# A change to a kernel

A Trainium2 kernel in raw Bass for eight cores. Each change is traced through the code before it is run; then its result is given, and at the end why.

## The inputs

From the reference program:

~~~python
kernel_name = 'mk_adaln_d1_jaxref_2048_075c8a'
~~~

The reference program's inputs, by name, type and shape, before any split over the cores:

~~~text
L0_attn_x: float32 [4, 2048, 2048]
L0_attn_wq: float32 [2048, 2048]
L0_attn_wk: float32 [2048, 2048]
L0_attn_wv: float32 [2048, 2048]
L0_attn_wo: float32 [2048, 2048]
L0_ffn_w1: float32 [8192, 2048]
L0_ffn_w2: float32 [8192, 2048]
L0_ffn_w3: float32 [2048, 8192]
L0_c: float32 [4, 2048]
L0_wmod: float32 [2048, 12288]
~~~

## The kernel

This version passes the check below. Parts that the changes do not touch are left out, as marked.

~~~python
import math
from contextlib import ExitStack
import numpy as np
import concourse.bass as bass
import concourse.mybir as mybir
from concourse.bass_utils import run_bass_kernel_spmd
F32 = mybir.dt.float32
BF16 = mybir.dt.bfloat16
AF = mybir.ActivationFunctionType
ALU = mybir.AluOpType
AX = mybir.AxisListType
B, T, D, NH, HD = 4, 2048, 2048, 16, 128
DFF = 8192
NKC = D // 128
NFC = DFF // 128
OWN = 1024
NTT = OWN // 128
SCALE_S = 1.0 / math.sqrt(HD)
MAGIC = 12582912.0
MODV = (2, 4, 3, 5)
TWO_PI = 2.0 * math.pi
CW1 = float(np.float32(TWO_PI))
# ... lines 23 to 25 left out
PI_HALF = float(np.float32(math.pi / 2))
PI_HALF_LO = float(np.float64(math.pi / 2) - np.float64(np.float32(math.pi / 2)))
PI_F = float(np.float32(math.pi))
NU = NH * NTT
def unit_items(u):
    h, i = u // 8, u % 8
    if h < 12:
        g = h // 4 + 1
        p = [("K", h + 1, t) for t in range(4)] + [("Q", h + 1, t) for t in range(2)]
        p += [("V", g, 4 * (h % 4) + t) for t in range(4)]
        place = {0: (0, 1), 1: ("a", 2), 2: (3, "m0"), 3: ("a", 4),
                 4: (5, 6), 5: ("a", 7), 6: (8, "m1"), 7: ("a", 9)}[i]
    elif h < 15:
        p = [("K", h + 1, t) for t in range(4)] + [("Q", h + 1, t) for t in range(2)]
        place = {0: (0, None), 1: ("a", 1), 2: (2, "m0"), 3: ("a", None),
                 4: (3, None), 5: ("a", 4), 6: (5, "m1"), 7: ("a", None)}[i]
    else:
        p = []
        place = {0: (None, None), 1: ("a", None), 2: ("m0", None), 3: ("a", None),
                 4: (None, None), 5: ("a", None), 6: ("m1", None), 7: ("a", None)}[i]
    out = []
    for w in place:
        if w is None or (w == "a" and u < 3):
            out.append(None)
        elif w == "a":
            out.append(("AV", (u - 3) // 2, 0))
        elif w == "m0" or w == "m1":
            out.append(("M", 2 * h + (w == "m1"), 0))
        else:
            out.append(p[w])
    return out
ITEMS = []
for tg in range(4):
    ITEMS += [("V", 0, 4 * tg + t) for t in range(4)]
    ITEMS.append(("K", 0, tg))
    if tg < 2:
        ITEMS.append(("Q", 0, tg))
for u in range(NU):
    ITEMS += [it for it in unit_items(u) if it]
ITEMS.append(("AV", 63, 0))
INDEX = {it: n for n, it in enumerate(ITEMS)}
FREED = []
for n, it in enumerate(ITEMS):
    FREED.append((FREED[n - 2] if n >= 2 else 0) + (2 if it[0] in "KQ" else 1))
DONE = {it: n + 1 for it, n in INDEX.items()}
ROPE_ORDER = [n for n, it in enumerate(ITEMS) if it[0] in "KQ"]
ROPED = {ITEMS[n]: m for m, n in enumerate(ROPE_ORDER)}
PIECES = [("k", 0), ("q", 0)]
# ... lines 74 to 77 left out
PIECE = {pc: n for n, pc in enumerate(PIECES)}
def piece_done(n):
    kind, i = PIECES[n]
    return DONE[{"k": ("K", i, 3), "q": ("Q", i, 1), "m": ("M", i // 2, 0)}[kind]]
def build(nc):
    x_d = nc.dram_tensor("x", [T, D], F32, kind="ExternalInput").ap()
    cvec_d = nc.dram_tensor("cvec", [128, NKC], F32, kind="ExternalInput").ap()
    pos_d = nc.dram_tensor("pos", [1, T], F32, kind="ExternalInput").ap()
    wmc_d = nc.dram_tensor("wmc", [8, 128, NKC, 512], F32, kind="ExternalInput").ap()
    wmr_d = nc.dram_tensor("wmr", [D, 4 * D], F32, kind="ExternalInput").ap()
    wq_d = nc.dram_tensor("wq", [NH, 128, NKC, 128], F32, kind="ExternalInput").ap()
    wk_d = nc.dram_tensor("wk", [NH, 128, NKC, 128], F32, kind="ExternalInput").ap()
    wv_d = nc.dram_tensor("wv", [4, 128, NKC, 512], F32, kind="ExternalInput").ap()
    wo_d = nc.dram_tensor("wo", [4, 128, NKC, 512], F32, kind="ExternalInput").ap()
    w1_d = nc.dram_tensor("w1", [NFC, 128, NKC * 128], F32, kind="ExternalInput").ap()
    w2_d = nc.dram_tensor("w2", [NFC, 128, NKC * 128], F32, kind="ExternalInput").ap()
    w3_d = nc.dram_tensor("w3", [4 * 16, 128, 4 * 512], F32, kind="ExternalInput").ap()
    out_d = nc.dram_tensor("out", [OWN, D], F32, kind="ExternalOutput").ap()
    y_d = nc.dram_tensor("yspill", [NH, 128, OWN], BF16, kind="Internal").ap()
    x2_d = nc.dram_tensor("x2spill", [OWN, D], F32, kind="Internal").ap()
    row_d = nc.dram_tensor("modrow", [4, D], F32, kind="Internal").ap()
# ... lines 99 to 103 left out
    def sb(name, shape, dtype, kb):
        return nc.alloc_sbuf_tensor_at(name, shape, dtype, offset=base + int(kb * 1024)).ap()
# ... lines 106 to 114 left out
    cst = sb("cst", [128, 4], F32, 4.09375)
    st = sb("st", [128, 24], F32, 4.125)
    mv = sb("mv", [128, 4], F32, 4.25)
# ... lines 118 to 122 left out
    tk = sb("tk", [128, 16], F32, 4.4375)
# ... lines 124 to 141 left out
    modt = sb("modt", [128, 512], F32, 204)
    mring = sb("mring", [128, 4 * NKC * 512], BF16, 5)
    xrg = sb("xrg", [128, 4 * 2048], F32, 149)
    xh03 = sb("xh03", [128, 4 * 2048], BF16, 97)
    xh45 = sb("xh45", [128, 2 * 2048], BF16, 181)
    ra = sb("ra", [64, 1024], F32, 81)
    rn = sb("rn", [64, 1024], F32, 85)
    rr = sb("rr", [64, 1024], F32, 89)
    rp = sb("rp", [64, 1024], F32, 93)
    ysb = sb("ysb", [128, NH * OWN], BF16, 5)
    wob = [sb("wo0", [128, NKC * 512], BF16, 113), sb("wo1", [128, NKC * 512], BF16, 81),
           sb("wo2", [128, NKC * 512], BF16, 37), sb("wo3", [128, NKC * 512], BF16, 53)]
# ... lines 154 to 177 left out
    PA = nc.alloc_psum_tensor("PA", [128, 2048], F32).ap()
    PB = nc.alloc_psum_tensor("PB", [128, 1024], F32).ap()
    PC = nc.alloc_psum_tensor("PC", [128, 1024], F32).ap()
    stack = ExitStack()
    def sem(name):
        return stack.enter_context(nc.semaphore(name))
    def sems(name, n):
        return [sem("%s%d" % (name, i)) for i in range(n)]
    ld_small, x_ld, mod_ld = sem("ld_small"), sems("x_ld", 4), sems("mod_ld", 4)
# ... lines 187 to 190 left out
    w_ld, x2_ld, out_st = sems("w_ld", 4), sems("x2_ld", 8), sems("out_st", 8)
    v_const, v_rope, v_hl, v_ca = sem("v_const"), sem("v_rope"), sem("v_hl"), sem("v_ca")
    v_bn, v_ag, v_rs, v_xh, v_ln = sem("v_bn"), sem("v_ag"), sem("v_rs"), sem("v_xh"), sem("v_ln")
    g_free = sems("g_free", 2)
    v_rot, v_max, v_bias, v_gate = sem("v_rot"), sem("v_max"), sem("v_bias"), sem("v_gate")
    v_rec, v_norm, v_tc, v_row = sem("v_rec"), sem("v_norm"), sem("v_tc"), sem("v_row")
    v_ws, v_ev, v_x2, v_bn2, v_ag2 = sem("v_ws"), sem("v_ev"), sem("v_x2"), sem("v_bn2"), sem("v_ag2")
# ... lines 198 to 201 left out
    a_rope, a_silu, a_std, a_ln, a_exp = (
        sem("a_rope"), sem("a_silu"), sem("a_std"), sem("a_ln"), sem("a_exp"))
# ... lines 204 to 208 left out
    pe_mod, pe_ln, pe_g, pe_s, pe_t = (
        sem("pe_mod"), sem("pe_ln"), sem("pe_g"), sem("pe_s"), sem("pe_t"))
# ... lines 211 to 213 left out
    def part(t, i, n):
        return t[:, i * n:(i + 1) * n]
    G = [part(PC, 0, 512), part(PC, 1, 512)]
    TB = [part(PB, 0, 512).bitcast(BF16), part(PB, 1, 512).bitcast(BF16)]
    LNB = [part(PA, i, 512).bitcast(BF16) for i in range(4)] + TB
    xh = [part(xh03, i, 2048) for i in range(4)] + [part(xh45, i, 2048) for i in range(2)]
# ... lines 220 to 223 left out
    ACC = [part(PA, i, 512) for i in range(4)] + [part(PB, i, 512) for i in range(2)] + G
# ... lines 225 to 228 left out
    LAST_PROJ = DONE[("Q", 15, 1)]
    mxt, amx, ainv, s3, dd, ms, rs3, m3 = [part(tok8, i, 8) for i in range(8)]
    def freed_for(items):
        need = [0, 0]
        for it in items:
            n = INDEX[it]
            need[n % 2] = max(need[n % 2], FREED[n])
        return need
    def chunk(n):
        return flat[n // 128][(n % 128) * 131072:(n % 128 + 1) * 131072].rearrange(
            "(p n) -> p n", p=128)
    def ring_of(tau, hf):
        return 3 * tau + hf if tau < 128 else 384 + 2 * (tau - 128) + hf
    def sync_program(e):
        e.dma_start(out=cvec[:, 0:NKC], in_=cvec_d[:, :]).then_inc(ld_small, 16)
        e.dma_start(out=tab[:, 0:3], in_=fr_d[:, :]).then_inc(ld_small, 16)
        e.dma_start(out=idf[:, :], in_=eye_d[:, :]).then_inc(ld_small, 16)
        e.dma_start(out=rp[:, :],
                    in_=pos_d[0:1, 0:1024].broadcast_to((64, 1024))).then_inc(ld_small, 16)
        for t in range(4):
            e.dma_start(out=part(xrg, t, 2048),
                        in_=x_d[t * 128:(t + 1) * 128, :]).then_inc(x_ld[t], 16)
        e.wait_ge(v_rope, 12)
        e.dma_start(out=rp[:, :],
                    in_=pos_d[0:1, 1024:2048].broadcast_to((64, 1024))).then_inc(ld_small, 16)
        for t in range(4, 16):
            e.wait_ge(v_xh, t - 3)
            e.dma_start(out=part(xrg, t % 4, 2048),
                        in_=x_d[t * 128:(t + 1) * 128, :]).then_inc(x_ld[t % 4], 16)
        def load_abs(n):
            e.dma_start(out=part(absr, n % 4, 1024), in_=chunk(n)).then_inc(abs_ld[n % 4], 16)
        e.wait_ge(v_xh, 16)
        e.wait_ge(pe_ln, 32)
        for n in range(4):
            load_abs(n)
        for u in range(NU):
# ... lines 265 to 280 left out
            if u == 122:
                e.wait_ge(v_norm, 121)
                e.wait_ge(row_st, 64 * 3)
                e.dma_start(out=gab[:, :],
                            in_=row_d[0:1, :].broadcast_to((128, D))).then_inc(ga_ld, 16)
                e.wait_ge(pe_g, LAST_PROJ)
                e.wait_ge(y_st[0], 16 * 30)
# ... lines 288 to 292 left out
        e.wait_ge(a_abs, 256)
        e.dma_start(out=cbb[:, :], in_=row_d[1:2, :].broadcast_to((128, D))).then_inc(cs_ld, 16)
        e.dma_start(out=sbb[:, :], in_=row_d[2:3, :].broadcast_to((128, D))).then_inc(cs_ld, 16)
        e.dma_start(out=part(xres, 1, 2048), in_=x_d[128:256, :]).then_inc(xr_ld[1], 16)
        for tt in range(NTT):
# ... lines 298 to 305 left out
        def slot_free(n):
            m = n - 4
            if m < 0:
                e.wait_ge(v_cb, 8)
                e.wait_ge(p_sb, 8)
            elif m < 384 and m % 3 == 2:
                e.wait_ge(a_abs, 256 + m // 3 + 1)
            elif m < 384:
                e.wait_ge(v_t, 2 * (m // 3) + m % 3 + 1)
            else:
                e.wait_ge(v_t, 256 + m - 384 + 1)
        def load_tile(tau):
            src = (w1_d, w2_d)[tau % 2][tau // 2] if tau < 128 else w3_d[tau - 128]
            for hf in range(2):
                n = ring_of(tau, hf)
                slot_free(n)
                e.dma_start(out=part(wld, n % 4, 1024),
                            in_=part(src, hf, 1024)).then_inc(w_ld[n % 4], 16)
            if tau < 128:
                n = 3 * tau + 2
                slot_free(n)
                e.dma_start(out=part(wld, n % 4, 1024),
                            in_=chunk(256 + tau)).then_inc(w_ld[n % 4], 16)
# ... lines 329 to 331 left out
        e.wait_ge(row_st, 64 * 4)
        e.dma_start(out=gbb[:, :], in_=row_d[3:4, :].broadcast_to((128, D))).then_inc(gb_ld, 16)
        def load_x2(m):
            dgq, tt = m // 8, m % 8
            e.dma_start(out=xo[tt][:, :],
                        in_=x2_d[tt * 128:(tt + 1) * 128, dgq * 512:(dgq + 1) * 512]).then_inc(
                x2_ld[tt], 16)
        def store_out(m):
            dgq, tt = m // 8, m % 8
            e.wait_ge(v_out, m + 1)
            e.dma_start(out=out_d[tt * 128:(tt + 1) * 128, dgq * 512:(dgq + 1) * 512],
                        in_=xo[tt][:, :]).then_inc(out_st[tt], 16)
# ... lines 344 to 359 left out
        for tt in range(8):
            e.wait_ge(out_st[tt], 16 * 4)
    def gpsimd_program(e):
        for m in range(8):
            if m >= 4:
                e.wait_ge(pe_mod, m - 3)
            e.dma_start(out=part(mring, m % 4, NKC * 512),
                        in_=wmc_d[m].rearrange("p k n -> p (k n)")).then_inc(mod_ld[m % 4], 16)
        def load_piece(n):
            kind, i = PIECES[n]
            if n >= 5:
                e.wait_ge(pe_g, piece_done(n - 5))
            if kind == "m":
                v, kc = MODV[i // 16] - 2, i % 16
                src = wmr_d[kc * 128:(kc + 1) * 128, v * D:(v + 1) * D]
            else:
                src = (wk_d if kind == "k" else wq_d)[i].rearrange("p k n -> p (k n)")
            e.dma_start(out=part(wrg, n % 5, 2048), in_=src).then_inc(wr_ld[n % 5], 16)
        def load_wv(g):
            if g:
                e.wait_ge(pe_g, DONE[("V", g - 1, 15)])
            e.dma_start(out=wvb[:, :], in_=wv_d[g].rearrange("p k n -> p (k n)")).then_inc(wv_ld, 16)
        def load_wo(c):
            e.dma_start(out=wob[c][:, :],
                        in_=wo_d[c].rearrange("p k n -> p (k n)")).then_inc(wo_ld[c], 16)
        load_wv(0)
        load_piece(0)
        load_piece(1)
        n = 2
        for h in range(NH):
            if h < 15:
                load_piece(n)
                load_piece(n + 1)
                n += 2
            if h % 4 == 0 and h < 12:
                load_wv(h // 4 + 1)
            if h == 13:
                e.wait_ge(pe_g, DONE[("AV", 47, 0)])
                load_wo(0)
                load_wo(1)
            for j in range(4):
                load_piece(n)
                n += 1
        e.wait_ge(pe_g, LAST_PROJ)
        load_wo(2)
        load_wo(3)
        e.wait_ge(cs_ld, 32)
        for tt in range(NTT):
            e.wait_ge(v_cb, tt + 1)
            e.tensor_tensor(out=h2b[tt % 2][:, :], in0=h2b[tt % 2][:, :], in1=sbb[:, :],
                            op=ALU.add).then_inc(p_sb)
        e.wait_ge(v_q, NTT)
        e.memset(sqacc[:, :], 0.0).then_inc(p_init)
        e.wait_ge(p_init, 1)
        for f in range(NFC):
            e.wait_ge(a_sqh, f + 1)
            if f:
                e.wait_ge(p_sq, f)
            e.tensor_tensor(out=sqacc[:, :], in0=sqacc[:, :], in1=ubuf[:, :],
                            op=ALU.add).then_inc(p_sq)
    def vector_program(e):
        e.memset(cst[:, 0:1], 1e-5)
# ... lines 422 to 430 left out
                        op=ALU.subtract).then_inc(v_hl)
        e.tensor_copy(out=smat.rearrange("p (k t) -> p k t", t=32),
                      in_=hl2[:, :, 0:1].broadcast_to((128, NKC, 32))).then_inc(v_hl)
        e.wait_ge(ld_small, 64)
        e.tensor_copy(out=idb[:, :], in_=idf[:, :]).then_inc(v_hl)
        e.wait_ge(a_rope, 6)
        for q in range(4):
            n, tb = 11 * q, q % 2
            if q == 2:
                e.wait_ge(ld_small, 80)
            if q:
                e.wait_ge(v_rope, n)
            e.tensor_scalar_mul(out=ra[:, :], in0=rp[:, :],
                                scalar1=tab[:, 6 + tb:7 + tb]).then_inc(v_rope)
            e.wait_ge(v_rope, n + 1)
            e.tensor_scalar(out=rn[:, :], in0=ra[:, :], scalar1=R2PI, scalar2=MAGIC,
                            op0=ALU.mult, op1=ALU.add).then_inc(v_rope)
            e.wait_ge(v_rope, n + 2)
            e.tensor_scalar_add(out=rn[:, :], in0=rn[:, :], scalar1=-MAGIC).then_inc(v_rope)
            if q:
                e.wait_ge(a_rope, 6 + q)
            e.wait_ge(v_rope, n + 3)
            e.scalar_tensor_tensor(out=rr[:, :], in0=rn[:, :], scalar=-CW1, in1=ra[:, :],
                                   op0=ALU.mult, op1=ALU.add).then_inc(v_rope)
            for i, cw in enumerate((CW2, CW3)):
                e.wait_ge(v_rope, n + 4 + i)
                e.scalar_tensor_tensor(out=rr[:, :], in0=rn[:, :], scalar=-cw, in1=rr[:, :],
                                       op0=ALU.mult, op1=ALU.add).then_inc(v_rope)
            e.wait_ge(v_rope, n + 6)
            if tb == 0:
                e.tensor_scalar_add(out=rr[:, :], in0=rr[:, :], scalar1=PI_HALF).then_inc(v_rope)
                e.wait_ge(v_rope, n + 7)
                e.tensor_scalar_add(out=rr[:, :], in0=rr[:, :], scalar1=PI_HALF_LO).then_inc(v_rope)
            else:
                e.tensor_scalar(out=ra[:, :], in0=rr[:, :], scalar1=-PI_F, scalar2=CW1,
                                op0=ALU.is_lt, op1=ALU.mult).then_inc(v_rope)
                e.wait_ge(v_rope, n + 7)
                e.tensor_tensor(out=rr[:, :], in0=rr[:, :], in1=ra[:, :], op=ALU.add).then_inc(v_rope)
            e.wait_ge(v_rope, n + 8)
            e.tensor_scalar(out=ra[:, :], in0=rr[:, :], scalar1=PI_F, scalar2=-CW1,
                            op0=ALU.is_gt, op1=ALU.mult).then_inc(v_rope)
            e.wait_ge(v_rope, n + 9)
            e.tensor_tensor(out=rr[:, :], in0=rr[:, :], in1=ra[:, :], op=ALU.add).then_inc(v_rope)
            e.wait_ge(v_rope, n + 10)
            e.tensor_scalar(out=rr[:, :], in0=rr[:, :], scalar1=-PI_F, scalar2=PI_F,
                            op0=ALU.max, op1=ALU.min).then_inc(v_rope)
        def ln_evict(m):
            tg, kp = m // 8, m % 8
            e.wait_ge(pe_ln, m + 1)
            for kc in (2 * kp, 2 * kp + 1):
                e.tensor_scalar(out=h_sb[:, kc * T + tg * 512:kc * T + (tg + 1) * 512],
                                in0=part(LNB[m % 6], kc % 2, 512), scalar1=modc[:, kc:kc + 1],
                                scalar2=modc[:, 16 + kc:17 + kc], op0=ALU.mult,
                                op1=ALU.add).then_inc(v_ln)
        def ln_stats(t):
            xt = part(xrg, t % 4, 2048)
            e.wait_ge(x_ld[t % 4], 16 * (t // 4 + 1))
            if t:
                e.wait_ge(v_ag, t)
            for c in range(4):
                i = e.bn_stats(out=st[:, c * 6:(c + 1) * 6], in_=part(xt, c, 512))
            i.then_inc(v_bn)
            e.wait_ge(v_bn, t + 1)
            e.bn_aggr(out=mv[:, 0:2], in_=st[:, :]).then_inc(v_ag)
            e.wait_ge(a_std, t + 1)
            if t:
                e.wait_ge(v_xh, t)
            e.reciprocal(out=mv[:, 3:4], in_=mv[:, 2:3]).then_inc(v_rs)
            e.wait_ge(v_rs, 2 * t + 1)
            e.tensor_scalar(out=tk[:, 0:1], in0=mv[:, 0:1], scalar1=mv[:, 3:4], scalar2=-1.0,
                            op0=ALU.mult, op1=ALU.mult).then_inc(v_rs)
            if t >= 6:
                e.wait_ge(pe_ln, 8 * ((t - 6) // 4 + 1))
            e.wait_ge(v_rs, 2 * t + 2)
            e.tensor_scalar(out=xh[t % 6], in0=xt, scalar1=mv[:, 3:4], scalar2=tk[:, 0:1],
                            op0=ALU.mult, op1=ALU.add).then_inc(v_xh)
        def rotate(kind, h, t):
            n = INDEX[(kind, h, t)]
            m = ROPED[(kind, h, t)]
            ps = G[n % 2]
            cs = slice(t * 512, (t + 1) * 512)
            dst = part(ksb, h % 2, T) if kind == "K" else part(qsb, h % 2, OWN)
            e.wait_ge(pe_g, n + 1)
            if m:
                b = ROPE_ORDER[m - 1]
                e.wait_ge(g_free[b % 2], FREED[b])
            e.tensor_tensor(out=rt1[:, :], in0=ps[0:64, :], in1=cosT[:, cs],
                            op=ALU.mult).then_inc(v_rot)
            e.tensor_tensor(out=rt2[0:32, :], in0=ps[32:64, :], in1=sinT[32:64, cs],
                            op=ALU.mult).then_inc(v_rot)
            e.tensor_tensor(out=rt2[32:64, :], in0=ps[0:32, :], in1=sinT[0:32, cs],
                            op=ALU.mult).then_inc(v_rot)
            e.wait_ge(v_rot, 3 * m + 3)
            e.tensor_tensor(out=dst[0:64, cs], in0=rt1[:, :], in1=rt2[:, :],
                            op=ALU.add).then_inc(g_free[n % 2])
        for t in range(4):
            ln_stats(t)
        e.wait_ge(pe_mod, 8)
        e.tensor_reduce(out=modc[:, :], in_=G[0][:, 0:64].rearrange("p (n t) -> p n t", t=2),
                        axis=AX.X, op=ALU.add).then_inc(v_ca)
        e.wait_ge(v_ca, 1)
        e.tensor_scalar_add(out=modc[:, 0:16], in0=modc[:, 0:16], scalar1=1.0).then_inc(v_ca)
        e.wait_ge(v_ca, 2)
        for kp in range(1, 8, 2):
            ln_evict(kp)
        for tg in range(4):
            if tg < 3:
                for t in range(4 * tg + 4, 4 * tg + 8):
                    ln_stats(t)
                for kp in range(1, 8, 2):
                    ln_evict(8 * tg + 8 + kp)
            rotate("K", 0, tg)
            if tg < 2:
                rotate("Q", 0, tg)
        def add_row(i):
            n, v = INDEX[("M", i, 0)], i // 8
            e.wait_ge(pe_g, n + 1)
            if i % 8 == 0:
                if v:
                    e.wait_ge(row_st, 64 * v)
                e.tensor_copy(out=modacc[:, :], in_=G[n % 2]).then_inc(g_free[n % 2])
                return
            before = INDEX[("M", i - 1, 0)]
            e.wait_ge(g_free[before % 2], FREED[before])
            e.tensor_tensor(out=modacc[:, :], in0=G[n % 2], in1=modacc[:, :],
                            op=ALU.add).then_inc(g_free[n % 2])
            if i % 8 == 7:
                e.wait_ge(g_free[n % 2], FREED[n])
                if v == 0 or v == 3:
                    ng = 4 if v else 0
                    e.tensor_scalar(out=modt[:, :], in0=modacc[:, :], scalar1=0.0, scalar2=2.0,
                                    op0=ALU.is_ge, op1=ALU.mult).then_inc(v_gate)
                    e.wait_ge(v_gate, ng + 1)
                    e.tensor_scalar_add(out=modt[:, :], in0=modt[:, :], scalar1=-1.0).then_inc(v_gate)
                    e.wait_ge(v_gate, ng + 2)
                    e.tensor_tensor(out=modacc[:, :], in0=modacc[:, :], in1=modt[:, :],
                                    op=ALU.mult).then_inc(v_gate)
                    e.wait_ge(v_gate, ng + 3)
                    e.tensor_scalar_max(out=modacc[:, :], in0=modacc[:, :],
                                        scalar1=0.25).then_inc(v_gate)
                    e.wait_ge(v_gate, ng + 4)
                    e.tensor_tensor(out=modacc[:, :], in0=modacc[:, :], in1=modt[:, :],
                                    op=ALU.mult).then_inc(v_row)
                else:
                    e.tensor_scalar_add(out=modacc[:, :], in0=modacc[:, :],
                                        scalar1=1.0 if v == 1 else 0.0).then_inc(v_row)
        def unit_evict(it):
            if it and it[0] in "KQ":
                rotate(*it)
            elif it and it[0] == "M":
                add_row(it[1])
        def copy_t(u):
            e.wait_ge(pe_t, 2 * u + 1)
            e.tensor_copy(out=ptr4[:, 0:8, u % 4 * 128:(u % 4 + 1) * 128],
                          in_=TB[0].rearrange("p (k s) -> p k s", k=8)).then_inc(v_tc)
# ... lines 586 to 653 left out
        def quantise(tt):
            e.wait_ge(a_qm, tt + 1)
            e.tensor_scalar_add(out=qtb[tt % 2][:, :], in0=h2b[tt % 2][:, :],
                                scalar1=-MAGIC).then_inc(v_q)
            e.wait_ge(v_tk, 6 * tt + 4)
            if tt:
                e.wait_ge(pe_du, tt)
            e.tensor_scalar_mul(out=dg1[:, :], in0=idf[:, :],
                                scalar1=d1c[:, tt:tt + 1]).then_inc(v_dg)
        def put_du(tt):
            e.wait_ge(pe_du, tt + 1)
            e.tensor_copy(out=part(du1, tt, 128), in_=G[1][:, 0:128]).then_inc(v_du)
# ... lines 666 to 751 left out
        e.reciprocal(out=ainv, in_=amx).then_inc(v_bd)
# ... lines 753 to 762 left out
        def quant3(k3):
            e.tensor_tensor(out=part(qt3, k3 % 2, 1024), in0=part(hff, k3, OWN), in1=sbc[:, :],
                            op=ALU.mult).then_inc(v_qt)
            e.wait_ge(v_qt, k3 + 1)
            e.tensor_scalar(out=part(hff, k3, OWN), in0=part(qt3, k3 % 2, 1024), scalar1=MAGIC,
                            scalar2=MAGIC, op0=ALU.add, op1=ALU.subtract).then_inc(v_q3)
        def out_scale():
            e.tensor_tensor(out=dd, in0=d2c[:, :], in1=d2c[:, :], op=ALU.mult).then_inc(v_bd)
            e.wait_ge(pe_bd, 3)
            e.wait_ge(v_bd, 8)
            e.scalar_tensor_tensor(out=ms, in0=PB[:, 0:8], scalar=1.0 / DFF, in1=dd, op0=ALU.mult,
                                   op1=ALU.mult).then_inc(v_bd)
        def out_scale2():
            e.wait_ge(a_bd, 1)
            e.reciprocal(out=rs3, in_=ms).then_inc(v_bd)
            e.wait_ge(v_bd, 10)
            e.tensor_tensor(out=m3, in0=mxt, in1=rs3, op=ALU.mult).then_inc(v_bd)
            e.wait_ge(v_bd, 11)
            e.tensor_scalar(out=m3, in0=m3, scalar1=1e-5, scalar2=1.0 / 127.0, op0=ALU.max,
                            op1=ALU.mult).then_inc(v_bd)
            e.wait_ge(v_bd, 12)
            e.tensor_scalar_mul(out=m3, in0=m3, scalar1=wsm[:, 2:3]).then_inc(v_bd)
            e.wait_ge(v_bd, 13)
            e.wait_ge(gb_ld, 16)
        def finish(m):
            dgq, tt = m // 8, m % 8
            e.wait_ge(pe_acc, m + 1)
            e.scalar_tensor_tensor(out=part(etmp, m % 2, 512), in0=ACC[tt], scalar=m3[:, tt:tt + 1],
                                   in1=part(gbb, dgq, 512), op0=ALU.mult,
                                   op1=ALU.mult).then_inc(v_acc)
            e.wait_ge(x2_ld[tt], 16 * (dgq + 1))
            e.wait_ge(v_acc, m + 1)
            e.tensor_tensor(out=xo[tt][:, :], in0=xo[tt][:, :], in1=part(etmp, m % 2, 512),
                            op=ALU.add).then_inc(v_out)
        for j in range(64):
            if j < 16:
# ... lines 799 to 809 left out
    def scalar_program(e):
        e.wait_ge(v_const, 1)
        e.activation(out=tab[:, 4:5], in_=tab[:, 3:4], func=AF.Ln).then_inc(a_rope)
        e.wait_ge(ld_small, 64)
        e.wait_ge(a_rope, 1)
        for j in range(2):
            e.activation(out=tab[:, 5 + 2 * j:6 + 2 * j], in_=tab[:, j:j + 1], func=AF.Identity,
                         scale=tab[:, 4:5]).then_inc(a_rope)
        e.wait_ge(a_rope, 3)
        e.activation(out=tab[:, 6:7], in_=tab[:, 5:6], func=AF.Exp, scale=-1.0 / 64.0).then_inc(a_rope)
        e.activation(out=tab[:, 7:8], in_=tab[:, 7:8], func=AF.Exp, scale=-1.0 / 64.0).then_inc(a_rope)
        e.wait_ge(a_rope, 5)
        e.activation(out=tab[:, 7:8], in_=tab[:, 7:8], func=AF.Identity,
                     scale=tab[:, 2:3]).then_inc(a_rope)
        e.activation(out=cvec[:, NKC:2 * NKC], in_=cvec[:, 0:NKC], func=AF.Silu).then_inc(a_silu)
        for q in range(4):
            e.wait_ge(v_rope, 11 * q + 11)
            e.activation(out=(cosT, sinT)[q % 2][:, (q // 2) * 1024:(q // 2 + 1) * 1024],
                         in_=rr[:, :], func=AF.Sin).then_inc(a_rope)
        def ln_std(t):
            e.wait_ge(v_ag, t + 1)
            e.activation(out=mv[:, 2:3], in_=mv[:, 1:2], func=AF.Sqrt,
                         bias=cst[:, 0:1]).then_inc(a_std)
        def ln_evict(m):
            tg, kp = m // 8, m % 8
            e.wait_ge(pe_ln, m + 1)
            for kc in (2 * kp, 2 * kp + 1):
                e.activation(out=h_sb[:, kc * T + tg * 512:kc * T + (tg + 1) * 512],
                             in_=part(LNB[m % 6], kc % 2, 512), func=AF.Identity,
                             scale=modc[:, kc:kc + 1], bias=modc[:, 16 + kc:17 + kc]).then_inc(a_ln)
        def evict(it):
            if it is None or it[0] == "M":
                return
            n = INDEX[it]
            ps = G[n % 2]
            e.wait_ge(pe_g, n + 1)
            if it[0] in "KQ":
                kind, h, t = it
                dst = part(ksb, h % 2, T) if kind == "K" else part(qsb, h % 2, OWN)
                e.activation(out=dst[64:128, t * 512:(t + 1) * 512], in_=ps[64:128, :],
                             func=AF.Identity).then_inc(g_free[n % 2])
            elif it[0] == "V":
                _, g, t = it
                e.activation(out=part(part(vsb, g % 2, NKC * 512), t, 512), in_=ps[:, :],
                             func=AF.Identity).then_inc(g_free[n % 2])
            else:
                p = it[1]
                if p < 60:
                    if p >= 2:
                        e.wait_ge(y_st[p % 2], 16 * (p // 2))
                    dst = part(yst, p % 2, 256)
                else:
                    dst = part(part(ysb, 15, OWN), p - 60, 256)
                e.activation(out=dst, in_=ps[:, 0:256], func=AF.Identity).then_inc(g_free[n % 2])
        for t in range(4):
            ln_std(t)
        e.wait_ge(v_ca, 2)
        for kp in range(0, 8, 2):
            ln_evict(kp)
        for tg in range(4):
            for t in range(4):
                evict(("V", 0, 4 * tg + t))
                if tg < 3:
                    ln_std(4 * tg + 4 + t)
            if tg < 3:
                for kp in range(0, 8, 2):
                    ln_evict(8 * tg + 8 + kp)
            evict(("K", 0, tg))
            if tg < 2:
                evict(("Q", 0, tg))
        def abs_sum(n, buf, ld, cnt):
            e.wait_ge(ld, cnt)
            e.activation(out=buf, in_=buf, func=AF.Abs, accum_out=accw[:, n:n + 1]).then_inc(a_abs)
        def copy_t(u):
            e.wait_ge(pe_t, 2 * u + 2)
            e.activation(out=ptr4[:, 8:16, u % 4 * 128:(u % 4 + 1) * 128],
                         in_=TB[1].rearrange("p (k s) -> p k s", k=8),
                         func=AF.Identity).then_inc(a_tc)
        for u in range(NU):
            if u:
# ... lines 890 to 903 left out
        def norm2(tt):
            e.wait_ge(v_rs2, 2 * tt + 2)
            if tt >= 2:
                e.wait_ge(v_q, tt - 1)
            e.activation(out=h2b[tt % 2][:, :], in_=part(xres, tt % 2, 2048), func=AF.Identity,
                         scale=mv[:, 3:4], bias=tk[:, 0:1]).then_inc(a_h2)
        def square2(tt):
            e.wait_ge(p_sb, tt + 1)
            if tt >= 2:
                e.wait_ge(pe_qt, 2 * tt - 2)
            e.activation(out=qtb[tt % 2][:, :], in_=h2b[tt % 2][:, :], func=AF.Square,
                         accum_out=tk[:, 7:8]).then_inc(a_sq2)
            e.wait_ge(a_sq2, tt + 1)
            e.activation(out=tk[:, 2:3], in_=tk[:, 7:8], func=AF.Sqrt, scale=1.0 / D,
                         bias=cst[:, 1:2]).then_inc(a_rt)
        def scale2(tt):
            e.wait_ge(v_tk, 6 * tt + 6)
            e.activation(out=h2b[tt % 2][:, :], in_=h2b[tt % 2][:, :], func=AF.Identity,
                         scale=tk[:, 6:7], bias=cst[:, 2:3]).then_inc(a_qm)
        def copy_q(tt):
            for hf in range(2):
                e.wait_ge(pe_qt, 2 * tt + hf + 1)
                e.activation(out=q123[:, 8 * hf:8 * hf + 8, tt * 128:(tt + 1) * 128],
                             in_=TB[hf].rearrange("p (k s) -> p k s", k=8),
                             func=AF.Identity).then_inc(a_q12)
        for tt in range(NTT + 1):
            if tt:
# ... lines 931 to 942 left out
        def round_w(tau):
# ... lines 944 to 948 left out
            for hf in range(2):
                n = ring_of(tau, hf)
                e.wait_ge(w_ld[n % 4], 16 * (n // 4 + 1))
                e.activation(out=part(wld, n % 4, 1024), in_=part(wld, n % 4, 1024),
                             func=AF.Identity, scale=rws[:, col:col + 1],
                             bias=cst[:, 2:3]).then_inc(a_mg)
            if tau < 128:
                n = 3 * tau + 2
                abs_sum(256 + tau, part(wld, n % 4, 1024), w_ld[n % 4], 16 * (n // 4 + 1))
        def square_h(f):
            e.wait_ge(v_h, f + 1)
            e.activation(out=ubuf[:, :], in_=part(hff, f, OWN), func=AF.Square).then_inc(a_sqh)
        round_w(0)
        round_w(1)
        for f in range(NFC):
# ... lines 964 to 966 left out
            e.wait_ge(v_u1, f + 1)
            e.activation(out=ubuf[:, :], in_=ubuf[:, :], func=AF.Silu).then_inc(a_su)
            round_w(2 * f + 3)
        square_h(NFC - 1)
        round_w(130)
        round_w(131)
        e.wait_ge(v_bd, 9)
        e.activation(out=ms, in_=ms, func=AF.Sqrt, bias=cst[:, 1:2]).then_inc(a_bd)
        for tau in range(132, 192):
            round_w(tau)
    def tensor_program(e):
        e.wait_ge(v_hl, 4)
        for m in range(8):
            e.wait_ge(mod_ld[m % 4], 16 * (m // 4 + 1))
            for nt in range(4):
                c = 4 * m + nt
# ... lines 983 to 985 left out
                                                               kc * 512 + (nt + 1) * 128],
                                 part(hl, kc, 2), start=(kc == 0), stop=(kc == NKC - 1))
            i.then_inc(pe_mod)
        def ln_transpose(tg):
            e.wait_ge(v_xh, 4 * tg + 4)
            for kp in range(8):
                m = 8 * tg + kp
                if m == 0:
                    e.wait_ge(v_ca, 2)
                if m >= 6:
                    e.wait_ge((a_ln, v_ln)[m % 2], 2 * ((m - 6) // 2 + 1))
                for kc in (2 * kp, 2 * kp + 1):
                    for tq in range(4):
                        i = e.matmul(part(LNB[m % 6], 4 * (kc % 2) + tq, 128),
                                     part(xh[(4 * tg + tq) % 6], kc, 128), idb[:, :],
                                     is_transpose=True)
                i.then_inc(pe_ln)
        def bank_wait(n):
            if n >= 2:
                e.wait_ge(g_free[n % 2], FREED[n - 2])
        def project(kind, h, t):
            n = INDEX[(kind, h, t)]
            bank_wait(n)
            if kind == "V":
                if t == 0:
                    e.wait_ge(wv_ld, 16 * (h + 1))
                for kc in range(NKC):
                    i = e.matmul(G[n % 2], h_sb[:, kc * T + t * 128:kc * T + (t + 1) * 128],
                                 part(wvb, kc, 512), start=(kc == 0), stop=(kc == NKC - 1))
            else:
                pc = PIECE[(kind.lower(), h)]
                if t == 0:
                    e.wait_ge(wr_ld[pc % 5], 16 * (pc // 5 + 1))
                for kc in range(NKC):
                    i = e.matmul(G[n % 2], part(part(wrg, pc % 5, 2048), kc, 128),
                                 h_sb[:, kc * T + t * 512:kc * T + (t + 1) * 512],
                                 start=(kc == 0), stop=(kc == NKC - 1))
            i.then_inc(pe_g)
# ... lines 1024 to 1038 left out
        def mod_rows(i):
            n = INDEX[("M", i, 0)]
            bank_wait(n)
            for r in range(2):
                pc = PIECE[("m", 2 * i + r)]
                kc = (2 * i + r) % 16
                e.wait_ge(wr_ld[pc % 5], 16 * (pc // 5 + 1))
                for j in range(4):
                    ins = e.matmul(G[n % 2][32 * j:32 * j + 32, :], part(smat, kc, 32),
                                   part(part(wrg, pc % 5, 2048), j, 512),
                                   start=(r == 0), stop=(r == 1))
            ins.then_inc(pe_g)
        def item(it):
            if it is None:
                return
            if it[0] == "AV":
                weigh_values(it[1])
            elif it[0] == "M":
                mod_rows(it[1])
            else:
                project(*it)
        def scores(u):
            h, i = u // 8, u % 8
            if i == 0:
                for b, cnt in enumerate(freed_for([("K", h, t) for t in range(4)]
                                                  + [("Q", h, t) for t in range(2)])):
                    e.wait_ge(g_free[b], cnt)
            if u:
                e.wait_ge(a_exp, u)
            for kb in range(4):
                ins = e.matmul(part(PA, kb, 512), part(part(qsb, h % 2, OWN), i, 128),
                               part(part(ksb, h % 2, T), kb, 512), start=True, stop=True)
            ins.then_inc(pe_s)
        def transpose_p(u):
            e.wait_ge(v_norm, u + 1)
            for hf in range(2):
                if u:
                    e.wait_ge((v_tc, a_tc)[hf], u)
                for j in range(8):
                    i = e.matmul(part(TB[hf], j, 128), part(part(pex, u % 2, 2048), 8 * hf + j, 128),
                                 idb[:, :], is_transpose=True)
                i.then_inc(pe_t)
        ln_transpose(0)
        for tg in range(4):
            e.wait_ge(a_ln, 8 * tg + 8)
            e.wait_ge(v_ln, 8 * tg + 8)
            for t in range(4):
                project("V", 0, 4 * tg + t)
            if tg < 3:
                ln_transpose(tg + 1)
            project("K", 0, tg)
            if tg < 2:
                project("Q", 0, tg)
        for u in range(NU):
            scores(u)
            item(unit_items(u)[0])
            if u:
# ... lines 1096 to 1194 left out
def _host_prep(inputs, b, half):
    x = np.asarray(inputs["L0_attn_x"][b])
    own = half * OWN
    pos = (np.arange(T) + own) % T
    c = np.asarray(inputs["L0_c"][b])
    return {"x": np.ascontiguousarray(x[pos]).astype(np.float32),
            "cvec": np.ascontiguousarray(c.reshape(NKC, 128).T).astype(np.float32),
            "pos": pos.astype(np.float32).reshape(1, T)}
def _til(w, no, ni):
    return np.ascontiguousarray(
        np.asarray(w).reshape(no // 128, 128, ni // 128, 128).transpose(0, 3, 2, 1)
    ).astype(np.float32)
def _wide(w):
    return np.ascontiguousarray(
        np.asarray(w).T.reshape(NKC, 128, 4, 512).transpose(2, 1, 0, 3)).astype(np.float32)
# ... lines 1210 to 1233 left out
        b, half = core // 2, core % 2
# ... lines 1235 to 1240 left out
        b, half = core // 2, core % 2
# ... lines 1242 to 1245 left out
~~~

## The check

Each version is built for the chip and then run in the instruction-level simulator with its race detector on. The run must end, and the outputs must be finite and agree with the reference within bounds. A version can fail by a data race, a semaphore race, a deadlock, NaN or inf, wrong values, a read of memory that it has not written, or a refusal by the build. The simulator fills memory that was never written with NaN and refuses most reads of bytes that still belong to an earlier tile.

## Change 1, to the kernel above

~~~diff
--- before.py
+++ after.py
@@ -56,10 +56,10 @@
     return out
 ITEMS = []
 for tg in range(4):
-    ITEMS += [("V", 0, 4 * tg + t) for t in range(4)]
     ITEMS.append(("K", 0, tg))
     if tg < 2:
         ITEMS.append(("Q", 0, tg))
+    ITEMS += [("V", 0, 4 * tg + t) for t in range(4)]
 for u in range(NU):
     ITEMS += [it for it in unit_items(u) if it]
 ITEMS.append(("AV", 63, 0))
@@ -142,12 +142,15 @@
     modt = sb("modt", [128, 512], F32, 204)
     mring = sb("mring", [128, 4 * NKC * 512], BF16, 5)
     xrg = sb("xrg", [128, 4 * 2048], F32, 149)
+    st4 = sb("st4", [128, 4 * 24], F32, 201)
+    mv4 = sb("mv4", [128, 8], F32, 201.375)
+    ln4 = sb("ln4", [128, 12], F32, 201.5)
     xh03 = sb("xh03", [128, 4 * 2048], BF16, 97)
     xh45 = sb("xh45", [128, 2 * 2048], BF16, 181)
     ra = sb("ra", [64, 1024], F32, 81)
     rn = sb("rn", [64, 1024], F32, 85)
     rr = sb("rr", [64, 1024], F32, 89)
-    rp = sb("rp", [64, 1024], F32, 93)
+    rp = [sb("rp0", [64, 1024], F32, 93), sb("rp1", [64, 1024], F32, 69)]
     ysb = sb("ysb", [128, NH * OWN], BF16, 5)
     wob = [sb("wo0", [128, NKC * 512], BF16, 113), sb("wo1", [128, NKC * 512], BF16, 81),
            sb("wo2", [128, NKC * 512], BF16, 37), sb("wo3", [128, NKC * 512], BF16, 53)]
@@ -191,6 +194,7 @@
     w_ld, x2_ld, out_st = sems("w_ld", 4), sems("x2_ld", 8), sems("out_st", 8)
     v_const, v_rope, v_hl, v_ca = sem("v_const"), sem("v_rope"), sem("v_hl"), sem("v_ca")
     v_bn, v_ag, v_rs, v_xh, v_ln = sem("v_bn"), sem("v_ag"), sem("v_rs"), sem("v_xh"), sem("v_ln")
+    a_xh = sem("a_xh")
     g_free = sems("g_free", 2)
     v_rot, v_max, v_bias, v_gate = sem("v_rot"), sem("v_max"), sem("v_bias"), sem("v_gate")
     v_rec, v_norm, v_tc, v_row = sem("v_rec"), sem("v_norm"), sem("v_tc"), sem("v_row")
@@ -243,21 +247,22 @@
         e.dma_start(out=cvec[:, 0:NKC], in_=cvec_d[:, :]).then_inc(ld_small, 16)
         e.dma_start(out=tab[:, 0:3], in_=fr_d[:, :]).then_inc(ld_small, 16)
         e.dma_start(out=idf[:, :], in_=eye_d[:, :]).then_inc(ld_small, 16)
-        e.dma_start(out=rp[:, :],
-                    in_=pos_d[0:1, 0:1024].broadcast_to((64, 1024))).then_inc(ld_small, 16)
+        for half in range(2):
+            e.dma_start(out=rp[half][:, :], in_=pos_d[0:1, half * 1024:(half + 1) * 1024].broadcast_to(
+                (64, 1024))).then_inc(ld_small, 16)
         for t in range(4):
             e.dma_start(out=part(xrg, t, 2048),
                         in_=x_d[t * 128:(t + 1) * 128, :]).then_inc(x_ld[t], 16)
-        e.wait_ge(v_rope, 12)
-        e.dma_start(out=rp[:, :],
-                    in_=pos_d[0:1, 1024:2048].broadcast_to((64, 1024))).then_inc(ld_small, 16)
         for t in range(4, 16):
-            e.wait_ge(v_xh, t - 3)
+            if t == 6:
+                e.wait_ge(mod_ld[3], 32)
+            e.wait_ge((v_xh, a_xh)[t % 2], (t - 4) // 2 + 1)
             e.dma_start(out=part(xrg, t % 4, 2048),
                         in_=x_d[t * 128:(t + 1) * 128, :]).then_inc(x_ld[t % 4], 16)
         def load_abs(n):
             e.dma_start(out=part(absr, n % 4, 1024), in_=chunk(n)).then_inc(abs_ld[n % 4], 16)
-        e.wait_ge(v_xh, 16)
+        e.wait_ge(v_xh, 8)
+        e.wait_ge(a_xh, 8)
         e.wait_ge(pe_ln, 32)
         for n in range(4):
             load_abs(n)
@@ -360,7 +365,7 @@
         for tt in range(8):
             e.wait_ge(out_st[tt], 16 * 4)
     def gpsimd_program(e):
-        for m in range(8):
+        def load_mod(m):
             if m >= 4:
                 e.wait_ge(pe_mod, m - 3)
             e.dma_start(out=part(mring, m % 4, NKC * 512),
@@ -382,9 +387,12 @@
         def load_wo(c):
             e.dma_start(out=wob[c][:, :],
                         in_=wo_d[c].rearrange("p k n -> p (k n)")).then_inc(wo_ld[c], 16)
-        load_wv(0)
+        for m in range(7):
+            load_mod(m)
         load_piece(0)
         load_piece(1)
+        load_mod(7)
+        load_wv(0)
         n = 2
         for h in range(NH):
             if h < 15:
@@ -431,16 +439,14 @@
                         op=ALU.subtract).then_inc(v_hl)
         e.tensor_copy(out=smat.rearrange("p (k t) -> p k t", t=32),
                       in_=hl2[:, :, 0:1].broadcast_to((128, NKC, 32))).then_inc(v_hl)
-        e.wait_ge(ld_small, 64)
+        e.wait_ge(ld_small, 80)
         e.tensor_copy(out=idb[:, :], in_=idf[:, :]).then_inc(v_hl)
         e.wait_ge(a_rope, 6)
         for q in range(4):
             n, tb = 11 * q, q % 2
-            if q == 2:
-                e.wait_ge(ld_small, 80)
             if q:
                 e.wait_ge(v_rope, n)
-            e.tensor_scalar_mul(out=ra[:, :], in0=rp[:, :],
+            e.tensor_scalar_mul(out=ra[:, :], in0=rp[q // 2][:, :],
                                 scalar1=tab[:, 6 + tb:7 + tb]).then_inc(v_rope)
             e.wait_ge(v_rope, n + 1)
             e.tensor_scalar(out=rn[:, :], in0=ra[:, :], scalar1=R2PI, scalar2=MAGIC,
@@ -483,27 +489,45 @@
                                 scalar2=modc[:, 16 + kc:17 + kc], op0=ALU.mult,
                                 op1=ALU.add).then_inc(v_ln)
         def ln_stats(t):
-            xt = part(xrg, t % 4, 2048)
-            e.wait_ge(x_ld[t % 4], 16 * (t // 4 + 1))
-            if t:
+            q = t % 4
+            if q == 0 and t:
                 e.wait_ge(v_ag, t)
+            e.wait_ge(x_ld[q], 16 * (t // 4 + 1))
             for c in range(4):
-                i = e.bn_stats(out=st[:, c * 6:(c + 1) * 6], in_=part(xt, c, 512))
+                i = e.bn_stats(out=st4[:, q * 24 + c * 6:q * 24 + (c + 1) * 6],
+                               in_=xrg[:, q * 2048 + c * 512:q * 2048 + (c + 1) * 512])
             i.then_inc(v_bn)
-            e.wait_ge(v_bn, t + 1)
-            e.bn_aggr(out=mv[:, 0:2], in_=st[:, :]).then_inc(v_ag)
-            e.wait_ge(a_std, t + 1)
-            if t:
-                e.wait_ge(v_xh, t)
-            e.reciprocal(out=mv[:, 3:4], in_=mv[:, 2:3]).then_inc(v_rs)
-            e.wait_ge(v_rs, 2 * t + 1)
-            e.tensor_scalar(out=tk[:, 0:1], in0=mv[:, 0:1], scalar1=mv[:, 3:4], scalar2=-1.0,
-                            op0=ALU.mult, op1=ALU.mult).then_inc(v_rs)
+        def ln_means(tg):
+            if tg:
+                e.wait_ge(v_rs, 2 * tg)
+                e.wait_ge(a_std, tg)
+            e.wait_ge(v_bn, 4 * tg + 4)
+            for q in range(4):
+                e.bn_aggr(out=mv4[:, 2 * q:2 * q + 2], in_=part(st4, q, 24)).then_inc(v_ag)
+        def ln_scales(tg):
+            e.wait_ge(a_std, tg + 1)
+            if tg:
+                e.wait_ge(v_xh, 2 * tg)
+                e.wait_ge(a_xh, 2 * tg)
+            e.reciprocal(out=ln4[:, 4:8], in_=ln4[:, 0:4]).then_inc(v_rs)
+            e.wait_ge(v_rs, 2 * tg + 1)
+            e.scalar_tensor_tensor(out=ln4[:, 8:12], in0=mv4.rearrange("p (q t) -> p q t", t=2)[:, :, 0],
+                                   scalar=-1.0, in1=ln4[:, 4:8], op0=ALU.mult,
+                                   op1=ALU.mult).then_inc(v_rs)
+            e.wait_ge(v_rs, 2 * tg + 2)
+        def ln_apply(t):
+            q = t % 4
             if t >= 6:
                 e.wait_ge(pe_ln, 8 * ((t - 6) // 4 + 1))
-            e.wait_ge(v_rs, 2 * t + 2)
-            e.tensor_scalar(out=xh[t % 6], in0=xt, scalar1=mv[:, 3:4], scalar2=tk[:, 0:1],
-                            op0=ALU.mult, op1=ALU.add).then_inc(v_xh)
+            e.tensor_scalar(out=xh[t % 6], in0=part(xrg, q, 2048), scalar1=ln4[:, 4 + q:5 + q],
+                            scalar2=ln4[:, 8 + q:9 + q], op0=ALU.mult, op1=ALU.add).then_inc(v_xh)
+        def ln_group(tg):
+            for q in range(4):
+                ln_stats(4 * tg + q)
+            ln_means(tg)
+            ln_scales(tg)
+            ln_apply(4 * tg)
+            ln_apply(4 * tg + 2)
         def rotate(kind, h, t):
             n = INDEX[(kind, h, t)]
             m = ROPED[(kind, h, t)]
@@ -523,8 +547,7 @@
             e.wait_ge(v_rot, 3 * m + 3)
             e.tensor_tensor(out=dst[0:64, cs], in0=rt1[:, :], in1=rt2[:, :],
                             op=ALU.add).then_inc(g_free[n % 2])
-        for t in range(4):
-            ln_stats(t)
+        ln_group(0)
         e.wait_ge(pe_mod, 8)
         e.tensor_reduce(out=modc[:, :], in_=G[0][:, 0:64].rearrange("p (n t) -> p n t", t=2),
                         axis=AX.X, op=ALU.add).then_inc(v_ca)
@@ -535,13 +558,13 @@
             ln_evict(kp)
         for tg in range(4):
             if tg < 3:
-                for t in range(4 * tg + 4, 4 * tg + 8):
-                    ln_stats(t)
-                for kp in range(1, 8, 2):
-                    ln_evict(8 * tg + 8 + kp)
+                ln_group(tg + 1)
             rotate("K", 0, tg)
             if tg < 2:
                 rotate("Q", 0, tg)
+            if tg < 3:
+                for kp in range(1, 8, 2):
+                    ln_evict(8 * tg + 8 + kp)
         def add_row(i):
             n, v = INDEX[("M", i, 0)], i // 8
             e.wait_ge(pe_g, n + 1)
@@ -810,7 +833,7 @@
     def scalar_program(e):
         e.wait_ge(v_const, 1)
         e.activation(out=tab[:, 4:5], in_=tab[:, 3:4], func=AF.Ln).then_inc(a_rope)
-        e.wait_ge(ld_small, 64)
+        e.wait_ge(ld_small, 80)
         e.wait_ge(a_rope, 1)
         for j in range(2):
             e.activation(out=tab[:, 5 + 2 * j:6 + 2 * j], in_=tab[:, j:j + 1], func=AF.Identity,
@@ -826,10 +849,19 @@
             e.wait_ge(v_rope, 11 * q + 11)
             e.activation(out=(cosT, sinT)[q % 2][:, (q // 2) * 1024:(q // 2 + 1) * 1024],
                          in_=rr[:, :], func=AF.Sin).then_inc(a_rope)
-        def ln_std(t):
-            e.wait_ge(v_ag, t + 1)
-            e.activation(out=mv[:, 2:3], in_=mv[:, 1:2], func=AF.Sqrt,
-                         bias=cst[:, 0:1]).then_inc(a_std)
+        def ln_std(tg):
+            e.wait_ge(v_ag, 4 * tg + 4)
+            if tg:
+                e.wait_ge(v_rs, 2 * tg)
+            e.activation(out=ln4[:, 0:4], in_=mv4.rearrange("p (q t) -> p q t", t=2)[:, :, 1],
+                         func=AF.Sqrt, bias=cst[:, 0:1]).then_inc(a_std)
+        def ln_apply(t):
+            q = t % 4
+            e.wait_ge(v_rs, 2 * (t // 4) + 2)
+            if t >= 6:
+                e.wait_ge(pe_ln, 8 * ((t - 6) // 4 + 1))
+            e.activation(out=xh[t % 6], in_=part(xrg, q, 2048), func=AF.Identity,
+                         scale=ln4[:, 4 + q:5 + q], bias=ln4[:, 8 + q:9 + q]).then_inc(a_xh)
         def ln_evict(m):
             tg, kp = m // 8, m % 8
             e.wait_ge(pe_ln, m + 1)
@@ -861,22 +893,24 @@
                 else:
                     dst = part(part(ysb, 15, OWN), p - 60, 256)
                 e.activation(out=dst, in_=ps[:, 0:256], func=AF.Identity).then_inc(g_free[n % 2])
-        for t in range(4):
-            ln_std(t)
+        ln_std(0)
+        ln_apply(1)
+        ln_apply(3)
         e.wait_ge(v_ca, 2)
         for kp in range(0, 8, 2):
             ln_evict(kp)
         for tg in range(4):
+            evict(("K", 0, tg))
+            if tg < 2:
+                evict(("Q", 0, tg))
+            if tg < 3:
+                ln_std(tg + 1)
+                ln_apply(4 * tg + 5)
+                ln_apply(4 * tg + 7)
             for t in range(4):
                 evict(("V", 0, 4 * tg + t))
                 if tg < 3:
-                    ln_std(4 * tg + 4 + t)
-            if tg < 3:
-                for kp in range(0, 8, 2):
-                    ln_evict(8 * tg + 8 + kp)
-            evict(("K", 0, tg))
-            if tg < 2:
-                evict(("Q", 0, tg))
+                    ln_evict(8 * tg + 8 + 2 * t)
         def abs_sum(n, buf, ld, cnt):
             e.wait_ge(ld, cnt)
             e.activation(out=buf, in_=buf, func=AF.Abs, accum_out=accw[:, n:n + 1]).then_inc(a_abs)
@@ -987,7 +1021,8 @@
                                  part(hl, kc, 2), start=(kc == 0), stop=(kc == NKC - 1))
             i.then_inc(pe_mod)
         def ln_transpose(tg):
-            e.wait_ge(v_xh, 4 * tg + 4)
+            e.wait_ge(v_xh, 2 * tg + 2)
+            e.wait_ge(a_xh, 2 * tg + 2)
             for kp in range(8):
                 m = 8 * tg + kp
                 if m == 0:
@@ -1082,13 +1117,13 @@
         for tg in range(4):
             e.wait_ge(a_ln, 8 * tg + 8)
             e.wait_ge(v_ln, 8 * tg + 8)
+            project("K", 0, tg)
+            if tg < 2:
+                project("Q", 0, tg)
             for t in range(4):
                 project("V", 0, 4 * tg + t)
             if tg < 3:
                 ln_transpose(tg + 1)
-            project("K", 0, tg)
-            if tg < 2:
-                project("Q", 0, tg)
         for u in range(NU):
             scores(u)
             item(unit_items(u)[0])
~~~

### Trace

**Step 1. The hunks, in order.**
- ITEMS: in each `tg`, K (and Q) now come before the four V items. INDEX, FREED, DONE and the G-bank parity all change with it.
- Buffers: adds `st4` at 201, `mv4` at 201.375, `ln4` at 201.5. `rp` becomes two buffers, at 93 and 69 KiB.
- Semaphore: adds `a_xh`.
- sync: both pos loads are issued at the start. The x loads wait on `v_xh` or `a_xh` by parity, with `mod_ld[3] >= 32` added at t == 6. The wait before abs is split.
- gpsimd: `load_mod` becomes a function. Pieces 0 and 1 come before `load_mod(7)`, and `load_wv(0)` comes last.
- vector: `ld_small` 80, `rp[q // 2]`, LN in groups of four, rotate before `ln_evict`.
- scalar: `ld_small` 80, grouped `ln_std`, `ln_apply` for odd t. K/Q evicts come first, and V evicts are interleaved with `ln_evict`.
- tensor: `ln_transpose` waits on both counters. K/Q are projected before V, and the transposes follow V.

**Step 2. New index numbers.** tg 0: K=0, Q=1, V0..V3 = 2..5. tg 1: K=6, Q=7, V = 8..11. tg 2: K=12, V = 13..16. tg 3: K=17, V = 18..21. FREED: n=0 gives 2, n=1 gives 2, n=2 gives 3, n=3 gives 3, n=4 gives 4, n=5 gives 4, n=6 gives 6. The program order on PE (K, Q, V×4) matches ITEMS, so `pe_g` counts agree with `n + 1`.

**Step 3. Position loads.** Five DMAs increment `ld_small`, giving 80. Both consumers wait for 80, the full count, so no partial count is taken for completion. `rp1` is 4 KiB at 69..73. `mring` is 4·16·512·2 = 65536 bytes at 5..69, so the two only touch. The tenant of 69..73 from the left-out declarations is not visible. Within the printed declarations nothing else covers it.

**Step 4. Do the loads block each other?** `load_mod(4..6)` wait for `pe_mod` 1..3, and `load_mod(7)` waits for 4. The mod matmuls need `v_hl` 4, which needs `ld_small` 80 and no x tile. `mod_ld[3]` reaches 32 after m = 3 and m = 7. The sync wait at t == 6 is therefore met, and `load_wv(0)` follows. No cycle there.

**Step 5. LN group 0.** Vector runs `ln_stats(0..3)`, raising `v_bn` to 4. Four `bn_aggr` raise `v_ag` to 4. Scalar's `ln_std(0)` waits for `v_ag` 4 and gives `a_std` 1. The reciprocal and the product raise `v_rs` to 2. Vector applies tiles 0 and 2 (`v_xh` 2), and scalar applies 1 and 3 (`a_xh` 2). PE waits for both at 2. Every column of `mv4` and `ln4` is written before its reader's wait passes. The operands are SBUF slices on VectorE and ScalarE, with [128,1] scalars in fp32.

**Step 6. LN group 1, with K and Q of tg 0.** Vector enters `ln_group(1)` before `rotate("K", 0, 0)`. The x loads for t = 4..7 need `v_xh` 1, `a_xh` 1, `v_xh` 2, `a_xh` 2, all reached. `ln_scales(1)` needs `a_std` 2. Scalar's `ln_std(1)` comes after evicting K0 and Q0, which need `pe_g` 1 and 2. PE projects those two without a bank wait (n < 2) once `a_ln` and `v_ln` are 8. Both reach 8 from the group 0 evictions: four pairs of chunks each. `ln_apply(6)` and scalar's `ln_apply(7)` wait for `pe_ln` 8, already reached. Vector then rotates K0 and Q0, so `g_free[0]` and `g_free[1]` both reach 2.

**Step 7. V of tg 0 on PE.** `for t in range(4): project("V", 0, 4 * tg + t)` is followed by `if tg < 3: ln_transpose(tg + 1)`.
- V0, n=2: waits for `g_free[0] >= FREED[0]` = 2, met.
- V1, n=3: waits for `g_free[1] >= FREED[1]` = 2, met.
- V2, n=4: waits for `g_free[0] >= FREED[2]` = 3, so V0 must be evicted.
- V3, n=5: waits for `g_free[1] >= FREED[3]` = 3, so V1 must be evicted.

**Step 8. The same stretch on scalar.** Who supplies the eviction of V1? The loop now reads `evict(("V", 0, 4 * tg + t))` and then `ln_evict(8 * tg + 8 + 2 * t)`. At tg = 0 the queue holds evict V0, `ln_evict(8)`, evict V1, `ln_evict(10)`, and so on. Evict V0 waits for `pe_g` 3 and raises `g_free[0]` to 3, which releases V2. `ln_evict(8)` starts with `e.wait_ge(pe_ln, m + 1)`, that is `pe_ln >= 9`.

`ln_transpose(0)` supplies exactly 8 increments. The ninth comes from `ln_transpose(1)`, kp = 0, which stands on the PE queue after V3. V3 is held for `g_free[1] >= 3`. That bank has two increments so far (scalar and vector, for Q0), and the third comes only from evicting V1. On scalar that eviction stands behind `ln_evict(8)`.

**Step 9. Could anything else break this cycle?** Increments of `g_free[1]` come only from odd n. Vector's next rotate is K of tg 1, n = 6, which is even and needs `pe_g` 7. That is past V3, so it cannot help. Vector itself, after rotating Q0, enters `ln_evict(9)`, which waits for `pe_ln` 10 and is stuck too. Could PE reach the transposes past the waiting matmul? The Trainium skill's TensorE page keeps matmuls in program order, with only weight loads pulled ahead; a transpose is itself a matmul. Its PSUM page calls ScalarE's queue strict FIFO, so evict V1 cannot pass `ln_evict(8)` either. The cycle is therefore closed: scalar waits for PE's transposes, PE's V3 waits for scalar's V1 eviction. The removed order had all four V evictions before any `ln_evict` of the next group, and that separation is gone.

**Step 10. Remaining places, briefly.** The x reload of slot q after t ≥ 4 waits for the engine that applied that tile, by parity, and `bn_stats` of the tile precedes the apply through `v_rs`. `st4` reuse waits for `v_ag`, and `mv4` reuse waits for `v_rs` and `a_std`. `ln4[:, 4:12]` reuse waits for `v_xh` and `a_xh`, and `ln4[:, 0:4]` reuse waits for `v_rs`. The tenants near 201 KiB lie in left-out declarations and decide nothing here. G[0] is read by the modc reduce before `v_ca` 2, and PE's K0 comes after `a_ln` 8, so that bank is ordered.

**Step 11. Forecast.** No race is seen in the printed lines ahead of tg 0's V items. The cycle between V3's `bank_wait` (`g_free[1] >= 3`) and scalar's `ln_evict(8)` (`pe_ln >= 9`) is met on every schedule. The run is expected to stop there without ending.

Verdict before the run: it deadlocks (chance of passing: 3 in 100).

### Result

The version deadlocked.

~~~text
DeadlockException: Deadlock detected!
simulate(): machine quiescent with 5 timeline(s) still parked — deadlock:
  Core 0: ACT waits for PE, PE waits for ACT.
  Core 0: ACT is stuck at I-7684 (EventSemaphore, just before kernel.py:869): pe_ln (Sem217) is 8 and must be >= 9. PE I-11503 (Matmult, kernel.py:1034) would add 1, but comes 27 instructions after I-11476, where PE is stuck; 23 more instructions would add to it.
  Core 0: PE is stuck at I-11476 (EventSemaphore, just before kernel.py:1048): g_free1 (Sem165) is 2 and must be >= 3. ACT I-7688 (Activation, kernel.py:885) would add 1, but comes 4 instructions after I-7684, where ACT is stuck; 176 more instructions would add to it.
  Core 0: SP is stuck at I-157 (EventSemaphore, just before kernel.py:260): v_xh (Sem161) is 4 and must be >= 5. DVE I-2703 (TensorScalarPtr, kernel.py:522) would add 1, but comes 48 instructions after I-2655, where DVE is stuck; 3 more instructions would add to it.
  Core 0: PL is stuck at I-2044 (EventSemaphore, just before kernel.py:386): pe_g (Sem218) is 5 and must be >= 22. PE I-11492 (Matmult, kernel.py:1048) would add 1, but comes 16 instructions after I-11476, where PE is stuck; 250 more instructions would add to it.
  Core 0: DVE is stuck at I-2655 (EventSemaphore, just before kernel.py:487): pe_ln (Sem217) is 8 and must be >= 10. PE I-11503 (Matmult, kernel.py:1034) would add 1, but comes 27 instructions after I-11476, where PE is stuck; 23 more instructions would add to it.
~~~

## Trying a fix

Steps 7 to 9 found this fault. ACT's wait for `pe_ln` 9 is `ln_evict(8)`; PE's wait for `g_free1` 3 is V3's `bank_wait`. DVE's wait for 10 is `ln_evict(9)`. SP and PL only follow. The four V evictions must precede `ln_evict(8)`, matching the PE order.

~~~diff
--- before.py
+++ after.py
@@ -910,6 +910,7 @@
             for t in range(4):
                 evict(("V", 0, 4 * tg + t))
-                if tg < 3:
-                    ln_evict(8 * tg + 8 + 2 * t)
+            if tg < 3:
+                for kp in range(0, 8, 2):
+                    ln_evict(8 * tg + 8 + kp)
         def abs_sum(n, buf, ld, cnt):
             e.wait_ge(ld, cnt)
~~~

ScalarE now frees both banks for V2 and V3 before it asks for a transpose of the next group, so PE reaches `ln_transpose(tg + 1)`. The same four even evictions run per group, so `a_ln` still reaches 8 per group. K and Q of the next group find V2 and V3 freed. No buffer or count changes. The remaining risk is a tenant of 69 or 201 KiB in left-out lines, or a later fault that the deadlock hid. Chance of passing: 88 in 100.

The patched version passed the check.

The run confirms that the cycle is gone and that no later fault shows in the check; a chip was not tried. The patch cures the fault but gives up ScalarE's interleaving of V and `ln_evict`. The cause says "The four V evictions must precede `ln_evict(8)`"; by the counts only V0's and V1's must, because V3 waits for `FREED[3]`. The other place to mend is PE's V loop, with transposes before V3.

## Why change 1 failed

The rule follows from the code: two in-order queues never move again when each is held at a wait whose missing count can only come from an instruction that stands behind the other's wait. In the kernel before the change all four V evictions stood before the next group's `ln_evict`, which kept ScalarE from waiting for a transpose while PE's V items still needed a bank. A chip would hang too: the skill pages make ScalarE strict FIFO and keep matmuls in program order (not run).

The trace in hindsight. Steps 7 to 9 decided it, and they hold. `pe_g` at 5 confirms that K, Q, V0, V1 and V2 had finished, and DONE of ("V", 0, 15) is 22, the value PL waits for. Step 3 left the other tenants of 69 to 73 KiB, and step 10 those near 201 KiB, to left-out declarations. The deadlock did not settle those; the patched version passed with the same placements.

To carry over. When evictions on one engine are interleaved with waits on a later stage of another engine, list both queues in order and check that each wait's increment does not stand behind a bank wait which needs a later eviction on the first queue.
